# A change to a kernel

A Trainium2 kernel in raw Bass. Each change is traced through the code before it is run; then its result is given, and at the end why.

## The inputs

The reference program's inputs, by name, type and shape:

~~~text
L0_attn_x: float32 [2, 1024, 256]
L0_attn_Wq: float32 [256, 256]
L0_attn_Wk: float32 [256, 256]
L0_attn_Wv: float32 [256, 256]
L0_attn_Wo: float32 [256, 256]
L0_ffn_w_gate_up: float32 [2048, 256]
L0_ffn_w_down: float32 [256, 1024]
L1_attn_Wq: float32 [2048, 256]
L1_attn_Wk: float32 [512, 256]
L1_attn_Wv: float32 [512, 256]
L1_attn_Wo: float32 [256, 2048]
L1_attn_Wkc: float32 [32, 128]
L1_attn_Wgslc: float32 [16, 256]
L1_attn_Wgswa: float32 [16, 256]
L1_ffn_w_gate: float32 [1024, 256]
L1_ffn_w_up: float32 [1024, 256]
L1_ffn_w_down: float32 [256, 1024]
L2_attn_W_in: float32 [256, 4640]
L2_attn_b_in: float32 [4640]
L2_attn_conv_w: float32 [2560, 4]
L2_attn_conv_b: float32 [2560]
L2_attn_A_log: float32 [32]
L2_attn_D_param: float32 [32]
L2_attn_dt_bias: float32 [32]
L2_attn_norm_w: float32 [2048]
L2_attn_W_out: float32 [2048, 256]
L2_attn_b_out: float32 [256]
L2_attn_mup_vector: float32 [4640]
L2_ffn_w1: float32 [704, 256]
L2_ffn_w2: float32 [704, 256]
L2_ffn_w3: float32 [256, 704]
L3_attn_Ws: float32 [256, 32]
L3_attn_Wa: float32 [256, 32]
L3_attn_Wo: float32 [256, 256]
L3_attn_bo: float32 [256]
L3_ffn_router_w: float32 [256, 16]
L3_ffn_W1: float32 [16, 256, 512]
L3_ffn_W2: float32 [16, 512, 256]
~~~

## The kernel

This version passes the check below. Parts that the changes do not touch are left out, as marked.

~~~python
import numpy as np
from contextlib import ExitStack
import concourse.bass as bass
from concourse import mybir
F32 = mybir.dt.float32
U32 = mybir.dt.uint32
ALU = mybir.AluOpType
ACT = mybir.ActivationFunctionType
AX = mybir.AxisListType
T = 2048
NT = 16
D = 256
NEG = -1.0e30
X0, XNT0, CONST0, WA0, WF0, WK0, EX0, END = 0, 4096, 8192, 9216, 22528, 28672, 52000, 53200
class Lane:
    def __init__(self, name, sem):
        self.name, self.sem, self.count, self.seen, self.queue = name, sem, 0, {}, []
    def wait(self, tokens):
        for sem, value in tokens:
            if value > self.seen.get(id(sem), 0):
                self.seen[id(sem)] = value
                self.queue.append(lambda e, s=sem, v=value: e.wait_ge(s, v))
    def __call__(self, f, *tokens, mark=True):
        self.wait(flat(tokens))
        if not mark:
            self.queue.append(f)
            return None
        self.count += 1
        self.queue.append(lambda e, s=self.sem: f(e).then_inc(s, 1))
        return (self.sem, self.count)
    def last(self):
        return (self.sem, self.count)
def flat(tokens):
    for t in tokens:
        if t is None:
            continue
        if isinstance(t, list):
            yield from flat(t)
        else:
            yield t
class Ring:
    def __init__(self, bufs):
        self.bufs, self.free, self.at = bufs, [[] for _ in bufs], -1
    def take(self):
        self.at = (self.at + 1) % len(self.bufs)
        return self.at, self.bufs[self.at], self.free[self.at]
    def done(self, i, *tokens):
        self.free[i] = list(flat(tokens))
class Banks:
    def __init__(self, view, n):
        self.view, self.n, self.free, self.at = view, n, [[] for _ in range(n)], 0
    def take(self, two=True):
        w = 2 if two else 1
        self.at += self.at % w
        i = self.at % self.n
        self.at = i + w
        at = slice(i, i + w)
        return at, self.view[:, i * 512:(i + w) * 512], [self.free[j] for j in range(i, i + w)]
    def done(self, at, *tokens):
        for j in range(at.start, at.stop):
            self.free[j] = list(flat(tokens))
class K:
    def __init__(self, nc, ctx, ins, outs):
        self.nc, self.ins, self.outs = nc, ins, outs
        self.A = ctx.enter_context(nc.sbuf_tensor("arena", [128, END], F32))
        self.PS = ctx.enter_context(nc.psum_tensor("ps", [128, 8, 512], F32))
        mk = lambda n: ctx.enter_context(nc.semaphore(n))
        self.pe = Lane("pe", mk("s_pe"))
        self.act = Lane("act", mk("s_act"))
        self.dve = Lane("dve", mk("s_dve"))
        self.pool = Lane("pool", mk("s_pool"))
        self.sp = Lane("sp", mk("s_sp"))
        self.mk = mk
        self.dsem = {}
    def sb(self, at, *shape):
        n = int(np.prod(shape))
        assert at + n <= END
        v = self.A[:, at:at + n]
        if len(shape) == 2:
            v = v.rearrange("p (a b) -> p a b", a=shape[0])
        elif len(shape) == 3:
            v = v.rearrange("p (a b c) -> p a b c", a=shape[0], b=shape[1])
        return v
    def dma(self, name, out, in_, *tokens, lane=None):
        if name not in self.dsem:
            self.dsem[name] = [self.mk("d_" + name), 0]
        s = self.dsem[name]
        s[1] += 16
        (lane or self.sp)(lambda e, sem=s[0]: e.dma_start(out, in_).then_inc(sem, 16), *tokens, mark=False)
        return (s[0], s[1])
    def barrier(self):
        lanes = [self.pe, self.act, self.dve, self.pool]
        marks = [l.last() for l in lanes]
        for l in lanes + [self.sp]:
            l.wait(marks)
    def consts(self):
        pool, dve = self.pool, self.dve
        self.ident = self.sb(CONST0, 128)
        self.mask = self.sb(CONST0 + 128, 128)
# ... lines 100 to 103 left out
        self.misc = CONST0 + 400
        t0 = pool(lambda e: e.memset(self.ident, 0.0))
        t1 = pool(lambda e: e.memset(self.mask, 0.0))
        pool(lambda e: e.memset(self.ones, 1.0))
        pool(lambda e: e.memset(self.eps, 1e-5))
        pool(lambda e: e.memset(self.zero1, 0.0))
# ... lines 110 to 115 left out
    def norm(self, X, XNT, XN=None):
        pe, act, dve = self.pe, self.act, self.dve
        st = self.sb(WK0, 16, 6)
        mv = self.sb(WK0 + 96, 16, 2)
        sd = self.sb(WK0 + 128, 16)
        tmp = Ring([self.sb(WK0 + 256 + 256 * i, 256) for i in range(4)])
        ps = Ring([self.PS[:, i, :] for i in range(8)])
        for i in range(NT):
            t = dve(lambda e, i=i: e.bn_stats(st[:, i, :], X[:, i, :]))
            t = dve(lambda e, i=i: e.bn_aggr(mv[:, i, :], st[:, i, :]), t)
        t = act(lambda e: e.activation(sd, mv[:, :, 1], ACT.Sqrt, bias=self.eps), t)
        trs = dve(lambda e: e.reciprocal(sd, sd), t)
        tl = []
        tm = self.dve.last()
        for i0 in range(0, NT, 4):
            pend = []
            (b0, p0, f0), (b1, p1, f1) = ps.take(), ps.take()
            for i in range(i0, i0 + 4):
                if XN is None:
                    k, xn, fr = tmp.take()
                else:
                    xn, fr = XN[:, i, :], []
                t = dve(lambda e, i=i, xn=xn: e.tensor_scalar(xn, X[:, i, :], mv[:, i, 0:1], sd[:, i:i + 1],
                                                              ALU.subtract, ALU.mult), trs, tm, fr)
                for c, (p, f) in enumerate(((p0, f0), (p1, f1))):
                    t2 = pe(lambda e, p=p, xn=xn, c=c, j=i - i0: e.transpose(
                        p[:, j * 128:j * 128 + 128], xn[:, c * 128:c * 128 + 128], self.ident), t, f)
                if XN is None:
                    tmp.done(k, t2)
            a = act(lambda e, p=p0, i0=i0: e.activation(XNT[:, 0, i0 * 128:i0 * 128 + 512], p, ACT.Copy), t2)
            b = dve(lambda e, p=p1, i0=i0: e.tensor_copy(XNT[:, 1, i0 * 128:i0 * 128 + 512], p), t2)
            ps.done(b0, a)
            ps.done(b1, b)
            tl += [a, b]
        return tl
    def proj(self, ps, lhsT, rhs, n, nk, *tokens):
        for k in range(nk):
            t = self.pe(lambda e, k=k, a=lhsT(k), b=rhs(k): e.matmul(ps, a, b, start=(k == 0), stop=(k == nk - 1)),
                        *tokens, mark=(k == nk - 1))
        return t
    def project_add(self, X, first, n, ring, lhsT, rhs, nk, *tokens):
        for i in range(0, n, 2):
            pi, p, pf = ring.take()
            for j in range(2):
                t = self.proj(p[:, j * 256:j * 256 + 256], lambda k: lhsT(i + j, k), rhs, 256, nk, pf, *tokens)
            x = X[:, first + i:first + i + 2, :]
            t2 = self.dve(lambda e, p=p, x=x: e.tensor_tensor(x, x, p.rearrange("p (a b) -> p a b", a=2), ALU.add), t)
            ring.done(pi, t2)
        return t
    def ffn(self, X, XNT, nf, wg, wu, wd, rows, gate, work, tw, out_scale=None):
        pe, act, dve = self.pe, self.act, self.dve
        g_r = Ring([self.PS[:, i, :] for i in (0, 1)])
        u_r = Ring([self.PS[:, i, :] for i in (2, 3)])
        d_r = Ring([self.PS[:, i, :] for i in (4, 5, 6, 7)])
        tmp = Ring([self.sb(work + 512 * i, 512) for i in range(3)])
        H = Ring([self.sb(work + 1536 + 512 * nf * i, nf, 512) for i in range(2)])
        def up(tt):
            hi, h, hf = H.take()
            done = []
            tok = slice(tt * 512, tt * 512 + 512)
            for f in range(nf):
                r = rows(f)
                gi, g, gf = g_r.take()
                ui, u, uf = u_r.take()
                tg = self.proj(g[:r, :], lambda k: wg(k, f), lambda k: XNT[:, k, tok], 512, 2, gf, tw)
                tu = self.proj(u[:r, :], lambda k: wu(k, f), lambda k: XNT[:, k, tok], 512, 2, uf, tw)
                ti, s, sf = tmp.take()
                ta = act(lambda e, s=s, g=g, r=r: e.activation(s[:r, :], g[:r, :], gate), tg, sf)
                g_r.done(gi, ta)
                td = dve(lambda e, s=s, u=u, r=r, f=f: e.tensor_tensor(h[:r, f, :], s[:r, :], u[:r, :], ALU.mult),
                         ta, tu, hf)
                u_r.done(ui, td)
                tmp.done(ti, td)
            return tt, hi, h, td
        def down(tt, hi, h, th):
            t = self.project_add(X, tt * 4, 4, d_r, lambda i, k: h[:rows(k), k, i * 128:i * 128 + 128],
                                 lambda k: wd(k)[:rows(k), :], nf, th, tw)
            H.done(hi, t)
        prev = None
        for tt in range(4):
            cur = up(tt)
            if prev:
                down(*prev)
            prev = cur
        down(*prev)
    def attend(self, units, nh, work, score, scale, pscale, pv, rings, npt=4, after=None):
        pe, act, dve, pool = self.pe, self.act, self.dve, self.pool
        s_r, t_r = rings
        PB = [self.sb(work + nh * 1024 * i, nh, 1024) for i in range(2)]
        PTr = Ring([self.sb(work + nh * 2048 + 128 * nh * i, nh * 128) for i in range(npt)])
        small = self.misc
        pfree = [[], []]
        evac = [0]
        def scores(n, u, h):
            qt = u[-1]
            nk = 128 * (qt + 1)
            q, k, tk = score(u, h)
            si, s, sf = s_r.take(nk > 512)
            for c in range(0, nk, 512):
                w = min(512, nk - c)
                t = pe(lambda e, c=c, w=w: e.matmul(s[:, c:c + w], q, k(c, c + w), start=True, stop=True), sf, tk,
                       mark=(c + 512 >= nk))
            if after:
                after(u, h, t)
            t = dve(lambda e: e.tensor_tensor(s[:, nk - 128:nk], s[:, nk - 128:nk], self.mask, ALU.add), t)
            st = self.sb(small + (n % 2) * 32, 4, 8)
            t = dve(lambda e: e.tensor_reduce(st[:, 0, h:h + 1], s[:, :nk], AX.X, ALU.max, negate=True), t,
                    pfree[n % 2])
            if scale != 1.0:
                t = dve(lambda e: e.tensor_scalar(st[:, 0, h:h + 1], st[:, 0, h:h + 1], scale, None, ALU.mult), t)
            P = PB[n % 2]
            t = act(lambda e: e.activation(P[:, h, :nk], s[:, :nk], ACT.Exp, bias=st[:, 0, h:h + 1], scale=scale,
                                           accum_out=st[:, 1, h:h + 1]), t, pfree[n % 2])
            s_r.done(si, t)
            if pscale is not None:
                t = dve(lambda e: e.reciprocal(st[:, 2, h:h + 1], st[:, 1, h:h + 1]), t)
                g = pscale(u, h)
                t = dve(lambda e: e.tensor_tensor(st[:, 3, h:h + 1], st[:, 2, h:h + 1], g, ALU.mult), t)
                t = pool(lambda e: e.tensor_scalar(P[:, h, :nk], P[:, h, :nk], st[:, 3, h:h + 1], 1.0, ALU.mult,
                                                   ALU.mult), t)
            return t
        def blocks(n, u, tp):
            qt = u[-1]
            P = PB[n % 2]
            pts = {}
            def tr(j):
                ti, tp_, tf = t_r.take()
                for h in range(nh):
                    t = pe(lambda e, h=h: e.transpose(tp_[:, h * 128:h * 128 + 128], P[:, h, j * 128:j * 128 + 128],
                                                      self.ident), tp[h], tf, mark=(h == nh - 1))
                pi, PT, pf = PTr.take()
                evac[0] += 1
                w = nh * 128
                if evac[0] % 2:
                    t2 = act(lambda e: e.activation(PT, tp_[:, :w], ACT.Copy), t, pf)
                else:
                    t2 = dve(lambda e: e.tensor_copy(PT, tp_[:, :w]), t, pf)
                t_r.done(ti, t2)
                pts[j] = (pi, PT, t2)
                if j == qt:
                    pfree[n % 2] = [t]
            def mul(j):
                pi, PT, t2 = pts[j]
                t = pv(u, j, PT, t2)
                PTr.done(pi, t)
            steps = [lambda j=j: tr(j) for j in range(qt + 1)]
            out = [steps[0]]
            for j in range(qt + 1):
                if j + 1 <= qt:
                    out.append(steps[j + 1])
                out.append(lambda j=j: mul(j))
            return out
        pending = []
        for n, u in enumerate(units):
            tp = []
            for h in range(nh):
                tp.append(scores(n, u, h))
                share = -(-len(pending) // (nh - h))
                for _ in range(share):
                    pending.pop(0)()
            pending = blocks(n, u, tp)
        while pending:
            pending.pop(0)()
    def layer0(self, X, XNT):
        pe, act, dve, pool = self.pe, self.act, self.dve, self.pool
        I = self.ins
        Wq, Wa, Wb = (self.sb(WA0 + 1024 * i, 2, 512) for i in range(3))
        Wv = self.sb(WA0 + 3072, 2, 256)
        Wo = self.sb(WA0 + 4096, 4, 256)
        Tq, Tc, Ts = (self.sb(WA0 + 5120 + 1024 * i, 1024) for i in range(3))
        tmp = Ring([self.sb(WA0 + 8192 + 512 * i, 512) for i in range(2)])
        Wgu = self.sb(WF0, 2, 2048)
# ... lines 288 to 291 left out
        tf = [self.dma("w_f", Wgu, I["l0_wgu"]), self.dma("w_f", Wd, I["l0_wd"])][-1:]
        self.norm(X, XNT)
        self.barrier()
        Q = self.sb(WK0, 4, 1024)
        Kt = self.sb(WK0 + 4096, 1024)
        V = self.sb(WK0 + 5120, 8, 16, 32)
        aT = self.sb(WK0 + 9216, 4, 1024)
        work = WK0 + 13312
        s_r = Banks(self.PS[:, 0:4, :].rearrange("p a b -> p (a b)"), 4)
        t_r = Ring([self.PS[:, i, :] for i in (4, 5)])
        o_r = Ring([self.PS[:, i, :] for i in (6, 7)])
        nrm = Ring([self.sb(WA0 + 9216 + 256 * i, 2, 128) for i in range(2)])
        t_one = pool(lambda e: e.memset(V[:, :, :, 16:32], 1.0))
        t_zero = pool(lambda e: e.memset(Q, 0.0))
        state = {}
        def make_qk(b, ht):
            free = state.get("qfree")
            done = []
            for tt in range(2):
                tok = slice(b * 1024 + tt * 512, b * 1024 + tt * 512 + 512)
                o = slice(tt * 512, tt * 512 + 512)
                W = slice(ht * 128, ht * 128 + 128)
                si, s, sf = s_r.take()
                ta = self.proj(s[:, 0:512], lambda k: Wa[:, k, W], lambda k: XNT[:, k, tok], 512, 2, sf, tw)
                tb = self.proj(s[:, 512:1024], lambda k: Wb[:, k, W], lambda k: XNT[:, k, tok], 512, 2, sf, tw)
                ti, tm, tf_ = tmp.take()
                t1 = dve(lambda e, s=s, o=o: e.tensor_tensor(Kt[:, o], s[:, 0:512], Tc[:, o], ALU.mult), ta, free)
                t2 = dve(lambda e, s=s, o=o, tm=tm: e.tensor_tensor(tm, s[:, 512:1024], Ts[:, o], ALU.mult), tb, tf_)
                t3 = pool(lambda e, o=o, tm=tm: e.tensor_tensor(Kt[:, o], Kt[:, o], tm, ALU.add), t1, t2)
                s_r.done(si, t2)
                tmp.done(ti, t3)
                si, s, sf = s_r.take(False)
                t = self.proj(s[:, 0:512], lambda k: Wq[:, k, W], lambda k: XNT[:, k, tok], 512, 2, sf, tw)
                for h in range(4):
                    r = slice(32 * h, 32 * h + 32)
                    t4 = dve(lambda e, s=s, o=o, r=r, h=h: e.tensor_tensor(Q[r, h, o], s[r, 0:512], Tq[r, o],
                                                                          ALU.mult), t, t_zero, free)
                s_r.done(si, t4)
                done += [t3, t4]
            state[(b, ht)] = done
        def make_v(b):
            for i in range(8):
                oi, o, of = o_r.take()
                tok = slice(b * 1024 + i * 128, b * 1024 + i * 128 + 128)
                t = self.proj(o[:, 0:256], lambda k: XNT[:, k, tok], lambda k: Wv[:, k, :], 256, 2, of, tw)
                t = act(lambda e, o=o, i=i: e.activation(V[:, i, :, 0:16],
                        o[:, 0:256].rearrange("p (h d) -> p h d", h=16), ACT.Copy), t, state.get("vfree"))
                o_r.done(oi, t)
            state["v"] = t
        cur = {}
        def score(u, h):
            b, ht, qt = u
            if (b, ht) not in state:
                make_qk(b, ht)
            return Q[:, h, qt * 128:qt * 128 + 128], lambda c0, c1: Kt[:, c0:c1], state[(b, ht)]
        def after_score(u, h, t):
            if u[-1] == 7 and h == 3:
                state["qfree"] = t
        def pv(u, j, PT, t2):
            b, ht, qt = u
            if j == 0:
                cur["o"] = o_r.take()
            oi, o, of = cur["o"]
            for h in range(4):
                t = pe(lambda e, h=h: e.matmul(o[32 * h:32 * h + 32, 0:128], V[:, j, ht * 4 + h, :],
                                               PT[:, h * 128:h * 128 + 128], start=(j == 0), stop=(j == qt)),
                       t2, of, state["v"], t_one, mark=(h == 3))
            if j == qt:
                ni, nb, nf = nrm.take()
                m = [16 + i % 16 for i in range(32)]
                ta = dve(lambda e: e.stream_shuffle(nb[:, 0, :], o[:, 0:128], m), t, nf)
                tb = dve(lambda e: e.reciprocal(nb[:, 1, :], nb[:, 0, :]), ta)
                tc = dve(lambda e: e.tensor_tensor(aT[:, ht, qt * 128:qt * 128 + 128], o[:, 0:128], nb[:, 1, :],
                                                   ALU.mult), tb, state.get("afree"))
                nrm.done(ni, tc)
                o_r.done(oi, tc)
                state["a"] = tc
                if qt == 7 and ht == 3:
                    state["vfree"] = t
                    out_proj(b)
            return t
        def out_proj(b):
            t = self.project_add(X, b * 8, 8, o_r, lambda i, k: aT[:, k, i * 128:i * 128 + 128],
                                 lambda k: Wo[:, k, :], 4, state["a"])
            state["afree"] = t
            if b == 0:
                make_v(1)
        make_v(0)
        units = [(b, ht, qt) for b in range(2) for ht in range(4) for qt in range(8)]
        self.attend(units, 4, work, score, 1.0, None, pv, (s_r, t_r), 3, after_score)
        self.barrier()
        self.ffn(X, XNT, 8, lambda k, f: Wgu[:, k, f * 128:f * 128 + 128],
# ... lines 384 to 386 left out
    def layer1(self, X, XNT):
        pe, act, dve, pool = self.pe, self.act, self.dve, self.pool
        I = self.ins
        Wq = self.sb(WA0, 2, 2048)
# ... lines 391 to 402 left out
        self.norm(X, XNT)
        self.barrier()
        Q = self.sb(WK0, 4, 1024)
        Kt = self.sb(WK0 + 4096, 1024)
        V = self.sb(WK0 + 5120, 8, 512)
        aT = self.sb(WK0 + 9216, 4, 1024)
        G = self.sb(WK0 + 13312, 16, 16)
        work = WK0 + 13568
        s_r = Banks(self.PS[:, 0:4, :].rearrange("p a b -> p (a b)"), 4)
        t_r = Ring([self.PS[:, i, :] for i in (4, 5)])
        o_r = Ring([self.PS[:, i, :] for i in (6, 7)])
        state, cur = {}, {}
        sg = self.sb(work, 16, 32)
        for i in range(NT):
            oi, o, of = o_r.take()
            t = self.proj(o[:, 0:32], lambda k: XNT[:, k, i * 128:i * 128 + 128], lambda k: Wg[:, k, :], 32, 2, of, tw)
            t = act(lambda e, o=o, i=i: e.activation(sg[:, i, :], o[:, 0:32], ACT.Sigmoid), t)
            o_r.done(oi, t)
        tg = dve(lambda e: e.tensor_tensor(G, sg[:, :, 0:16], sg[:, :, 16:32], ALU.add), t)
        state["sg"] = tg
        act.wait([tg])
        def rotate(W, dst, b, tt, *free):
            tok = slice(b * 1024 + tt * 512, b * 1024 + tt * 512 + 512)
            o = slice(tt * 512, tt * 512 + 512)
            si, s, sf = s_r.take(False)
            t = self.proj(s[:, 0:512], W, lambda k: XNT[:, k, tok], 512, 2, sf, tw)
            ti, tm, tf_ = tmp.take()
            t1 = dve(lambda e: e.tensor_tensor(dst[:, o], s[:, 0:512], Tc[:, o], ALU.mult), t, *free)
            dve(lambda e: e.tensor_tensor(tm[0:64, :], s[64:128, 0:512], Ts[64:128, o], ALU.mult), t, tf_)
            t2 = dve(lambda e: e.tensor_tensor(tm[64:128, :], s[0:64, 0:512], Ts[0:64, o], ALU.mult), t, tf_)
            t3 = pool(lambda e: e.tensor_tensor(dst[:, o], dst[:, o], tm, ALU.add), t1, t2)
            s_r.done(si, t2)
            tmp.done(ti, t3)
            return t3
        def make_qk(b, g):
            free = state.get("qfree")
            done = []
            for tt in range(2):
                done.append(rotate(lambda k: Wk[:, k, g * 128:g * 128 + 128], Kt, b, tt, free))
                for h in range(4):
                    c = (g * 4 + h) * 128
                    done.append(rotate(lambda k: Wq[:, k, c:c + 128], Q[:, h, :], b, tt, free))
            state[(b, g)] = done
        def make_v(b):
            for i in range(8):
                oi, o, of = o_r.take()
                tok = slice(b * 1024 + i * 128, b * 1024 + i * 128 + 128)
                t = self.proj(o, lambda k: XNT[:, k, tok], lambda k: Wv[:, k, :], 512, 2, of, tw)
                t = act(lambda e, o=o, i=i: e.activation(V[:, i, :], o, ACT.Copy), t, state.get("vfree"))
                o_r.done(oi, t)
            state["v"] = t
        def score(u, h):
            b, g, qt = u
            if (b, g) not in state:
                make_qk(b, g)
            return Q[:, h, qt * 128:qt * 128 + 128], lambda c0, c1: Kt[:, c0:c1], state[(b, g)]
        def after_score(u, h, t):
            if u[-1] == 7 and h == 3:
                state["qfree"] = t
        def pv(u, j, PT, t2):
            b, g, qt = u
            if j == 0:
                cur["o"] = o_r.take()
            oi, o, of = cur["o"]
            t = pe(lambda e: e.matmul(o, V[:, j, g * 128:g * 128 + 128], PT, start=(j == 0), stop=(j == qt)),
                   t2, of, state["v"])
            if j == qt:
                dst = aT[:, :, qt * 128:qt * 128 + 128]
                ta = act(lambda e: e.activation(dst, o.rearrange("p (h q) -> p h q", h=4), ACT.Copy), t,
                         state.get("afree"))
                o_r.done(oi, ta)
                state["a"] = ta
                if qt == 7:
                    if g == 3:
                        state["vfree"] = t
                    out_proj(b, g)
            return t
        def out_proj(b, g):
            t = self.project_add(X, b * 8, 8, o_r, lambda i, k: aT[:, k, i * 128:i * 128 + 128],
                                 lambda k: Wo[:, g * 4 + k, :], 4, state["a"])
            state["afree"] = t
            if (b, g) == (0, 3):
                make_v(1)
        make_v(0)
        units = [(b, g, qt) for b in range(2) for g in range(4) for qt in range(8)]
        self.attend(units, 4, work, score, float(np.float32(1.0) / np.sqrt(np.float32(128.0))),
                    lambda u, h: G[:, u[0] * 8 + u[2], u[1] * 4 + h:u[1] * 4 + h + 1], pv, (s_r, t_r), 3, after_score)
        self.barrier()
        self.ffn(X, XNT, 8, lambda k, f: Wgu[:, k, f * 128:f * 128 + 128],
                 lambda k, f: Wgu[:, k, 1024 + f * 128:1024 + f * 128 + 128], lambda k: Wd[:, k, :],
                 lambda f: 128, ACT.Silu, WK0, tf)
        self.barrier()
    def layer2(self, X, XNT):
        pe, act, dve, pool = self.pe, self.act, self.dve, self.pool
        I = self.ins
        Win = self.sb(WA0, 2, 4640)
# ... lines 499 to 516 left out
        for i in range(4):
            pool(lambda e, i=i: e.tensor_copy(ident4[:, i * 128:i * 128 + 128], self.ident))
        for i in range(NT):
            tx = pool(lambda e, i=i: e.tensor_tensor(X[:, i, :], X[:, i, :], bout, ALU.add), tw, dve.last())
        tbm = dve(lambda e: e.tensor_tensor(bm, bin_, mup, ALU.mult), tw)
        self.barrier()
        BC = self.sb(WK0, 4, 1024)
        BT = self.sb(WK0 + 4096, 8, 256)
        RAW = self.sb(WK0 + 6144, 2, 1032)
        XC = self.sb(WK0 + 8208, 2, 1024)
        XD = self.sb(WK0 + 10256, 8, 256)
        LT = self.sb(WK0 + 12304, 4, 8, 128)
        Y = self.sb(WK0 + 16400, 2, 1024)
        CP = self.sb(WK0 + 18448, 1024)
        R = self.sb(WK0 + 19472, 2048)
# ... lines 532 to 543 left out
        W = [self.sb(WK0 + 512 * i, 16, 32) for i in range(6)]
# ... lines 545 to 563 left out
        t2 = dve(lambda e: e.tensor_scalar(W[0], W[0], 0.0, None, ALU.max), tv)
# ... lines 565 to 583 left out
        def raw(col, tile, slot, b, *free):
            for tt in range(2):
                tok = slice(b * 1024 + tt * 512, b * 1024 + tt * 512 + 512)
                ai, p, af = aR.take()
                t = self.proj(p, lambda k: Win[:, k, col:col + 128], lambda k: XNT[:, k, tok], 512, 2, af)
                t = act(lambda e, p=p, tt=tt: e.activation(RAW[:, slot, 3 + tt * 512:3 + tt * 512 + 512], p,
                        ACT.Identity, scale=mup[:, tile:tile + 1], bias=bm[:, tile:tile + 1]), t, *free)
                aR.done(ai, t)
            return t
        def conv(slot, ct, dst, t, *free):
            t = dve(lambda e: e.tensor_scalar(dst, RAW[:, slot, 0:1024], cw[:, ct * 4:ct * 4 + 1], None, ALU.mult), t,
                    *free)
            for k in range(1, 4):
                t = dve(lambda e, k=k: e.scalar_tensor_tensor(dst, RAW[:, slot, k:k + 1024],
                        cw[:, ct * 4 + k:ct * 4 + k + 1], dst, ALU.mult, ALU.add), t)
            return t, act(lambda e: e.activation(dst, dst, ACT.Silu, bias=cb[:, ct:ct + 1]), t)
# ... lines 600 to 762 left out
        st = self.sb(WK0, 8)
        tmp = self.sb(WK0 + 512, 1408)
        ps = Ring([self.PS[:, i, :] for i in (0, 1)])
# ... lines 766 to 782 left out
        self.barrier()
        r = lambda f: 64 if f == 5 else 128
        self.ffn(X, XNT, 6, lambda k, f: W12[:, k, f * 128:f * 128 + r(f)],
                 lambda k, f: W12[:, k, 704 + f * 128:704 + f * 128 + r(f)], lambda k: W3[:, k, :],
                 r, ACT.Sigmoid, WK0, tf)
        self.barrier()
    def layer3(self, X, XNT):
        pe, act, dve, pool = self.pe, self.act, self.dve, self.pool
        I = self.ins
        Wsa = self.sb(WA0, 2, 64)
# ... lines 793 to 795 left out
        XN = self.sb(WA0 + 1024, 16, 256)
        QT, KT = self.sb(WA0 + 5120, 2048), self.sb(WA0 + 7168, 2048)
# ... lines 798 to 802 left out
        def load(e):
            i, w1, free = E1.take()
            self.dma(f"e{i}", w1, I["l3_w1"][:, e], free)
            te[e] = (i, w1, E2[i], self.dma(f"e{i}", E2[i], I["l3_w2"][:, e], free))
        for e in range(3):
            load(e)
        self.norm(X, XNT, XN)
        for i in range(NT):
            pool(lambda e, i=i: e.tensor_tensor(X[:, i, :], X[:, i, :], bo, ALU.add), tw, dve.last())
        self.barrier()
        s_r = Banks(self.PS[:, 0:4, :].rearrange("p a b -> p (a b)"), 4)
        t_r = Ring([self.PS[:, i, :] for i in (4, 5)])
        o_r = Ring([self.PS[:, i, :] for i in (6, 7)])
        LG = self.sb(WK0, 16, 16)
        M8 = self.sb(WK0 + 256, 16, 8)
        I8 = self.sb(WK0 + 384, 16, 8)
        IF = self.sb(WK0 + 512, 16, 2)
        PR = self.sb(WK0 + 544, 16, 2)
        io = self.sb(WK0 + 576, 16)
        C = self.sb(WK0 + 1024, 16, 16)
        C2 = self.sb(WK0 + 1280, 16, 16)
        oi, o, of = o_r.take()
        for i in range(NT):
            t = self.proj(o[:, i * 16:i * 16 + 16], lambda k: XNT[:, k, i * 128:i * 128 + 128], lambda k: Wr[:, k, :],
                          16, 2, of, tw)
        t = dve(lambda e: e.tensor_copy(LG, o[:, 0:256].rearrange("p (a b) -> p a b", a=16)), t)
        o_r.done(oi, t)
        tio = pool(lambda e: e.iota(io, pattern=[[1, 16]], base=0, channel_multiplier=0,
                                    allow_small_or_imprecise_dtypes=True))
        for i in range(NT):
            t1 = dve(lambda e, i=i: e.max(M8[:, i, :], LG[:, i, :]), t)
            t2 = dve(lambda e, i=i: e.max_index(I8[:, i, :].bitcast(U32), M8[:, i, :], LG[:, i, :]), t1)
        ti = dve(lambda e: e.tensor_copy(IF, I8[:, :, 0:2].bitcast(U32)), t2)
        t = dve(lambda e: e.tensor_tensor(PR[:, :, 1], M8[:, :, 1], M8[:, :, 0], ALU.subtract), t1)
        tx = act(lambda e: e.activation(PR[:, :, 1], PR[:, :, 1], ACT.Exp), t)
        t = dve(lambda e: e.tensor_scalar(PR[:, :, 0], PR[:, :, 1], 1.0, None, ALU.add), tx)
        t = dve(lambda e: e.reciprocal(PR[:, :, 0], PR[:, :, 0]), t)
        tp = dve(lambda e: e.tensor_tensor(PR[:, :, 1], PR[:, :, 1], PR[:, :, 0], ALU.mult), t)
        w3 = [128, 16, 16]
        iob = io.unsqueeze(1).broadcast_to(w3)
        tt_ = []
        for n, c in enumerate((C, C2)):
            t = dve(lambda e, n=n, c=c: e.tensor_tensor(c, iob, IF[:, :, n:n + 1].broadcast_to(w3), ALU.is_equal),
                    ti, tio)
            t = dve(lambda e, n=n, c=c: e.tensor_tensor(c, c, PR[:, :, n:n + 1].broadcast_to(w3), ALU.mult), t, tp)
            tt_.append(t)
        tC = dve(lambda e: e.tensor_tensor(C, C, C2, ALU.add), tt_)
        tq = []
        for tt in range(4):
            si, s, sf = s_r.take()
            k5 = slice(tt * 512, tt * 512 + 512)
            t = self.proj(s[0:64, 0:512], lambda k: Wsa[:, k, :], lambda k: XNT[:, k, k5], 512, 2, sf)
            t1 = act(lambda e, s=s, k5=k5: e.activation(QT[0:32, k5], s[0:32, 0:512], ACT.Copy), t)
            t2 = act(lambda e, s=s, k5=k5: e.activation(KT[0:32, k5], s[32:64, 0:512], ACT.Copy), t)
            s_r.done(si, t2)
            tq.append(t2)
        work = WK0 + 2048
        nb = Ring([self.sb(WK0 + 8192 + 512 * i, 512) for i in range(2)])
        cur = {}
        def score(u, h):
            b, qt = u
            o = b * 1024
            return (QT[0:32, o + qt * 128:o + qt * 128 + 128], lambda c0, c1: KT[0:32, o + c0:o + c1], tq)
        def pv(u, j, PT, t2):
            b, qt = u
            if j == 0:
                cur["o"] = o_r.take()
            oi, o, of = cur["o"]
            t = pe(lambda e: e.matmul(o[:, 0:256], PT, XN[:, b * 8 + j, :], start=(j == 0), stop=(j == qt)), t2, of)
            if j == qt:
                st = self.sb(self.misc + (qt % 2) * 32, 4, 8)
                ni, n, nf = nb.take()
                tr = dve(lambda e: e.reciprocal(st[:, 2, 0:1], st[:, 1, 0:1]), t)
                ta = dve(lambda e: e.tensor_scalar(n[:, 0:256], o[:, 0:256], st[:, 2, 0:1], None, ALU.mult), tr, nf)
                o_r.done(oi, ta)
                oi, o, of = o_r.take()
                for c in range(2):
                    tb = pe(lambda e, c=c, o=o: e.transpose(o[:, c * 128:c * 128 + 128], n[:, c * 128:c * 128 + 128],
                                                            self.ident), ta, of)
                tc = act(lambda e, o=o: e.activation(n[:, 256:512], o[:, 0:256], ACT.Copy), tb)
                o_r.done(oi, tc)
                oi, o, of = o_r.take()
                td = self.proj(o[:, 0:256], lambda k: n[:, 256 + k * 128:384 + k * 128], lambda k: Wo[:, k, :], 256, 2,
                               of, tc)
                nb.done(ni, td)
                x = X[:, b * 8 + qt, :]
                tf = dve(lambda e, o=o: e.tensor_tensor(x, x, o[:, 0:256], ALU.add), td)
                o_r.done(oi, tf)
            return t
        units = [(b, qt) for b in range(2) for qt in range(8)]
        self.attend(units, 1, work, score, float(np.float32(1.0 / np.sqrt(32))), None, pv, (s_r, t_r), 4)
        self.barrier()
        self.experts(X, XNT, C, te, load, E1)
    def experts(self, X, XNT, C, te, load, E1):
        pe, act, dve = self.pe, self.act, self.dve
        g_r = Ring([self.PS[:, i, :] for i in range(4)])
        d_r = Ring([self.PS[:, i, :] for i in range(4, 8)])
        H = Ring([self.sb(WK0 + 2048 + 2048 * i, 4, 512) for i in range(3)])
        def up(e_, tt):
            i, w1, w2, tw = te[e_]
            hi, h, hf = H.take()
            tok = slice(tt * 512, tt * 512 + 512)
            ta = []
            for f in range(4):
                gi, g, gf = g_r.take()
                t = self.proj(g, lambda k: w1[:, k, f * 128:f * 128 + 128], lambda k: XNT[:, k, tok], 512, 2, gf, tw)
                t = act(lambda e, g=g, f=f: e.activation(h[:, f, :], g, ACT.Silu), t, hf)
                g_r.done(gi, t)
                ta.append(t)
            return e_, tt, hi, h, ta
        def down(e_, tt, hi, h, ta):
            i, w1, w2, tw = te[e_]
            for j in range(0, 4, 2):
                di, d, df = d_r.take()
                for m in range(2):
                    t = self.proj(d[:, m * 256:m * 256 + 256],
                                  lambda k: h[:, k, (j + m) * 128:(j + m) * 128 + 128], lambda k: w2[:, k, :], 256, 4,
                                  df, ta)
                for m in range(2):
                    x = tt * 4 + j + m
                    t2 = dve(lambda e, d=d, m=m, x=x: e.scalar_tensor_tensor(X[:, x, :], d[:, m * 256:m * 256 + 256],
                             C[:, x, e_:e_ + 1], X[:, x, :], ALU.mult, ALU.add), t)
                d_r.done(di, t2)
            H.done(hi, t)
            if tt == 3 and e_ + 3 < 16:
                E1.done(i, t)
                load(e_ + 3)
        prev = None
        for e_ in range(16):
            for tt in range(4):
                cur = up(e_, tt)
                if prev:
                    down(*prev)
                prev = cur
        down(*prev)
def build(nc, ins, outs, first=0, layers=4):
    with ExitStack() as ctx:
        k = K(nc, ctx, ins, outs)
        block = ctx.enter_context(nc.Block())
        X = k.sb(X0, 16, 256)
        XNT = k.sb(XNT0, 2, 2048)
# ... lines 944 to 952 left out
        def _(e):
            for f in k.sp.queue:
                f(e)
        @block.tensor
        def _(e):
            for f in k.pe.queue:
                f(e)
        @block.scalar
        def _(e):
            for f in k.act.queue:
                f(e)
        @block.vector
        def _(e):
            for f in k.dve.queue:
                f(e)
        @block.gpsimd
        def _(e):
            for f in k.pool.queue:
                f(e)
def kmajor(w):
    k, n = w.shape
    return np.ascontiguousarray(w.reshape(k // 128, 128, n).transpose(1, 0, 2))
def rope(n, d):
    inv = (np.float32(1.0) / np.power(np.float32(10000.0), np.arange(d // 2, dtype=np.float32) / np.float32(d // 2)))
    ang = np.arange(n, dtype=np.float32)[:, None] * inv.astype(np.float32)[None, :]
    return np.cos(ang).T.astype(np.float32), np.sin(ang).T.astype(np.float32)
def layout(i):
# ... lines 980 to 995 left out
    a["l0_tq"] = np.tile(np.concatenate([c, c, -s, s]) * q, (4, 1))
    a["l0_tc"] = np.tile(np.concatenate([c, c, c, c]), (4, 1))
    a["l0_ts"] = np.tile(np.concatenate([-s, s, -s, s]), (4, 1))
# ... lines 999 to 1031 left out
def kernel(**inputs):
    import concourse.bacc as bacc
    from concourse.bass_utils import run_bass_kernel_spmd as run
    arrays = layout({k: np.asarray(v) for k, v in inputs.items()})
    arrays = {k: np.ascontiguousarray(v) for k, v in arrays.items()}
    nc = bacc.Bacc("TRN2", target_bir_lowering=False, num_devices=1)
    ins = {k: nc.dram_tensor(k, v.shape, mybir.dt.from_np(v.dtype), kind="ExternalInput").ap()
           for k, v in arrays.items()}
    outs = {"out": nc.dram_tensor("out", (128, 16, 256), F32, kind="ExternalOutput").ap()}
    build(nc, ins, outs)
    r = run(nc, [arrays], core_ids=[0]).results[0]["out"]
    return np.ascontiguousarray(r.reshape(128, 16, 256).transpose(1, 0, 2)).reshape(2, 1024, 256)
~~~

## The check

Each version is built for the chip and then run in the instruction-level simulator with its race detector on. The run must end, and the outputs must be finite and agree with the reference within bounds. A version can fail by a data race, a semaphore race, a deadlock, NaN or inf, wrong values, a read of memory that it has not written, or a refusal by the build. The simulator fills memory that was never written with NaN and refuses most reads of bytes that still belong to an earlier tile. The race detector takes semaphore waits and drains, with what follows from them, as order. Queue order serves between TensorE's matmuls and transposes, except in the row-tile case below; on another engine it does not order a compute instruction's write after an earlier compute instruction's read, whatever the distance. It also counts as data races, when nothing orders them, two engines on one PSUM bank and 32-partition quadrant, reads included; two matmuls from different row tiles of one tiling mode into one bank and quadrant; and two Pool instructions in which different Q7 cores both read or both write the same 16 partitions, the cores being counted from each operand's start partition. A wait on an engine's compute instruction covers its earlier compute instructions. Most reads of SBUF or PSUM bytes last written under another tensor's name are refused, padding included.

## Change 1, to the kernel above

~~~diff
--- before.py
+++ after.py
@@ -72,6 +72,7 @@
         self.sp = Lane("sp", mk("s_sp"))
         self.mk = mk
         self.dsem = {}
+        self.later = []
     def sb(self, at, *shape):
         n = int(np.prod(shape))
         assert at + n <= END
@@ -148,6 +149,10 @@
             ps.done(b1, b)
             tl += [a, b]
         return tl
+    def flush(self):
+        for f in self.later:
+            f()
+        self.later = []
     def proj(self, ps, lhsT, rhs, n, nk, *tokens):
         for k in range(nk):
             t = self.pe(lambda e, k=k, a=lhsT(k), b=rhs(k): e.matmul(ps, a, b, start=(k == 0), stop=(k == nk - 1)),
@@ -227,13 +232,15 @@
             t = act(lambda e: e.activation(P[:, h, :nk], s[:, :nk], ACT.Exp, bias=st[:, 0, h:h + 1], scale=scale,
                                            accum_out=st[:, 1, h:h + 1]), t, pfree[n % 2])
             s_r.done(si, t)
-            if pscale is not None:
+            if pscale is None:
+                return lambda: t
+            def finish(t=t):
                 t = dve(lambda e: e.reciprocal(st[:, 2, h:h + 1], st[:, 1, h:h + 1]), t)
-                g = pscale(u, h)
-                t = dve(lambda e: e.tensor_tensor(st[:, 3, h:h + 1], st[:, 2, h:h + 1], g, ALU.mult), t)
-                t = pool(lambda e: e.tensor_scalar(P[:, h, :nk], P[:, h, :nk], st[:, 3, h:h + 1], 1.0, ALU.mult,
-                                                   ALU.mult), t)
-            return t
+                t = dve(lambda e: e.tensor_tensor(st[:, 3, h:h + 1], g, st[:, 2, h:h + 1], ALU.mult), t)
+                return (dve if h == nh - 1 else pool)(lambda e: e.tensor_scalar(
+                    P[:, h, :nk], P[:, h, :nk], st[:, 3, h:h + 1], 1.0, ALU.mult, ALU.mult), t)
+            g = pscale(u, h)
+            return finish
         def blocks(n, u, tp):
             qt = u[-1]
             P = PB[n % 2]
@@ -259,23 +266,32 @@
                 t = pv(u, j, PT, t2)
                 PTr.done(pi, t)
             steps = [lambda j=j: tr(j) for j in range(qt + 1)]
-            out = [steps[0]]
+            out = steps[:2]
             for j in range(qt + 1):
-                if j + 1 <= qt:
-                    out.append(steps[j + 1])
+                out += steps[j + 2:j + 3]
                 out.append(lambda j=j: mul(j))
             return out
-        pending = []
+        rest, ready, fin = [], [], lambda: None
         for n, u in enumerate(units):
             tp = []
             for h in range(nh):
-                tp.append(scores(n, u, h))
-                share = -(-len(pending) // (nh - h))
-                for _ in range(share):
-                    pending.pop(0)()
-            pending = blocks(n, u, tp)
-        while pending:
-            pending.pop(0)()
+                nxt = scores(n, u, h)
+                fin()
+                self.flush()
+                fin = lambda nxt=nxt, tp=tp: tp.append(nxt())
+                if h == 0:
+                    for f in rest:
+                        f()
+                    k = min(2, len(ready) // 2) if nh > 1 else 0
+                    now, rest = ready[:len(ready) - k], ready[len(ready) - k:]
+                if h > 0 or nh == 1:
+                    for _ in range(-(-len(now) // max(nh - h, 1))):
+                        now.pop(0)()
+            ready = blocks(n, u, tp)
+        fin()
+        for f in rest + ready:
+            f()
+        self.flush()
     def layer0(self, X, XNT):
         pe, act, dve, pool = self.pe, self.act, self.dve, self.pool
         I = self.ins
@@ -298,8 +314,8 @@
         aT = self.sb(WK0 + 9216, 4, 1024)
         work = WK0 + 13312
         s_r = Banks(self.PS[:, 0:4, :].rearrange("p a b -> p (a b)"), 4)
-        t_r = Ring([self.PS[:, i, :] for i in (4, 5)])
-        o_r = Ring([self.PS[:, i, :] for i in (6, 7)])
+        t_r = Ring([self.PS[:, i, :] for i in (4, 5, 6)])
+        o_r = Ring([self.PS[:, 7, :]])
         nrm = Ring([self.sb(WA0 + 9216 + 256 * i, 2, 128) for i in range(2)])
         t_one = pool(lambda e: e.memset(V[:, :, :, 16:32], 1.0))
         t_zero = pool(lambda e: e.memset(Q, 0.0))
@@ -331,12 +347,12 @@
             state[(b, ht)] = done
         def make_v(b):
             for i in range(8):
-                oi, o, of = o_r.take()
+                oi, o, of = t_r.take()
                 tok = slice(b * 1024 + i * 128, b * 1024 + i * 128 + 128)
                 t = self.proj(o[:, 0:256], lambda k: XNT[:, k, tok], lambda k: Wv[:, k, :], 256, 2, of, tw)
                 t = act(lambda e, o=o, i=i: e.activation(V[:, i, :, 0:16],
                         o[:, 0:256].rearrange("p (h d) -> p h d", h=16), ACT.Copy), t, state.get("vfree"))
-                o_r.done(oi, t)
+                t_r.done(oi, t)
             state["v"] = t
         cur = {}
         def score(u, h):
@@ -357,21 +373,24 @@
                                                PT[:, h * 128:h * 128 + 128], start=(j == 0), stop=(j == qt)),
                        t2, of, state["v"], t_one, mark=(h == 3))
             if j == qt:
-                ni, nb, nf = nrm.take()
-                m = [16 + i % 16 for i in range(32)]
-                ta = dve(lambda e: e.stream_shuffle(nb[:, 0, :], o[:, 0:128], m), t, nf)
-                tb = dve(lambda e: e.reciprocal(nb[:, 1, :], nb[:, 0, :]), ta)
-                tc = dve(lambda e: e.tensor_tensor(aT[:, ht, qt * 128:qt * 128 + 128], o[:, 0:128], nb[:, 1, :],
-                                                   ALU.mult), tb, state.get("afree"))
-                nrm.done(ni, tc)
-                o_r.done(oi, tc)
-                state["a"] = tc
+                def normalise():
+                    ni, nb, nf = nrm.take()
+                    m = [16 + i % 16 for i in range(32)]
+                    ta = dve(lambda e: e.stream_shuffle(nb[:, 0, :], o[:, 0:128], m), t, nf)
+                    tb = dve(lambda e: e.reciprocal(nb[:, 1, :], nb[:, 0, :]), ta)
+                    tc = dve(lambda e: e.tensor_tensor(aT[:, ht, qt * 128:qt * 128 + 128], o[:, 0:128], nb[:, 1, :],
+                                                       ALU.mult), tb, state.get("afree"))
+                    nrm.done(ni, tc)
+                    o_r.done(oi, tc)
+                    state["a"] = tc
+                self.later.append(normalise)
                 if qt == 7 and ht == 3:
+                    self.flush()
                     state["vfree"] = t
                     out_proj(b)
             return t
         def out_proj(b):
-            t = self.project_add(X, b * 8, 8, o_r, lambda i, k: aT[:, k, i * 128:i * 128 + 128],
+            t = self.project_add(X, b * 8, 8, t_r, lambda i, k: aT[:, k, i * 128:i * 128 + 128],
                                  lambda k: Wo[:, k, :], 4, state["a"])
             state["afree"] = t
             if b == 0:
@@ -409,18 +428,19 @@
         G = self.sb(WK0 + 13312, 16, 16)
         work = WK0 + 13568
         s_r = Banks(self.PS[:, 0:4, :].rearrange("p a b -> p (a b)"), 4)
-        t_r = Ring([self.PS[:, i, :] for i in (4, 5)])
-        o_r = Ring([self.PS[:, i, :] for i in (6, 7)])
+        t_r = Ring([self.PS[:, i, :] for i in (4, 5, 6)])
+        o_r = Ring([self.PS[:, 7, :]])
         state, cur = {}, {}
         sg = self.sb(work, 16, 32)
         for i in range(NT):
-            oi, o, of = o_r.take()
+            oi, o, of = t_r.take()
             t = self.proj(o[:, 0:32], lambda k: XNT[:, k, i * 128:i * 128 + 128], lambda k: Wg[:, k, :], 32, 2, of, tw)
             t = act(lambda e, o=o, i=i: e.activation(sg[:, i, :], o[:, 0:32], ACT.Sigmoid), t)
-            o_r.done(oi, t)
+            t_r.done(oi, t)
         tg = dve(lambda e: e.tensor_tensor(G, sg[:, :, 0:16], sg[:, :, 16:32], ALU.add), t)
         state["sg"] = tg
         act.wait([tg])
+        scale = float(np.float32(1.0) / np.sqrt(np.float32(128.0)))
         def rotate(W, dst, b, tt, *free):
             tok = slice(b * 1024 + tt * 512, b * 1024 + tt * 512 + 512)
             o = slice(tt * 512, tt * 512 + 512)
@@ -439,17 +459,20 @@
             done = []
             for tt in range(2):
                 done.append(rotate(lambda k: Wk[:, k, g * 128:g * 128 + 128], Kt, b, tt, free))
+                o = slice(tt * 512, tt * 512 + 512)
+                done.append(pool(lambda e, o=o: e.tensor_scalar(Kt[:, o], Kt[:, o], scale, 1.0, ALU.mult, ALU.mult),
+                                 done[-1]))
                 for h in range(4):
                     c = (g * 4 + h) * 128
                     done.append(rotate(lambda k: Wq[:, k, c:c + 128], Q[:, h, :], b, tt, free))
             state[(b, g)] = done
         def make_v(b):
             for i in range(8):
-                oi, o, of = o_r.take()
+                oi, o, of = t_r.take()
                 tok = slice(b * 1024 + i * 128, b * 1024 + i * 128 + 128)
                 t = self.proj(o, lambda k: XNT[:, k, tok], lambda k: Wv[:, k, :], 512, 2, of, tw)
                 t = act(lambda e, o=o, i=i: e.activation(V[:, i, :], o, ACT.Copy), t, state.get("vfree"))
-                o_r.done(oi, t)
+                t_r.done(oi, t)
             state["v"] = t
         def score(u, h):
             b, g, qt = u
@@ -478,14 +501,14 @@
                     out_proj(b, g)
             return t
         def out_proj(b, g):
-            t = self.project_add(X, b * 8, 8, o_r, lambda i, k: aT[:, k, i * 128:i * 128 + 128],
+            t = self.project_add(X, b * 8, 8, t_r, lambda i, k: aT[:, k, i * 128:i * 128 + 128],
                                  lambda k: Wo[:, g * 4 + k, :], 4, state["a"])
             state["afree"] = t
             if (b, g) == (0, 3):
                 make_v(1)
         make_v(0)
         units = [(b, g, qt) for b in range(2) for g in range(4) for qt in range(8)]
-        self.attend(units, 4, work, score, float(np.float32(1.0) / np.sqrt(np.float32(128.0))),
+        self.attend(units, 4, work, score, 1.0,
                     lambda u, h: G[:, u[0] * 8 + u[2], u[1] * 4 + h:u[1] * 4 + h + 1], pv, (s_r, t_r), 3, after_score)
         self.barrier()
         self.ffn(X, XNT, 8, lambda k, f: Wgu[:, k, f * 128:f * 128 + 128],
@@ -811,8 +834,8 @@
             pool(lambda e, i=i: e.tensor_tensor(X[:, i, :], X[:, i, :], bo, ALU.add), tw, dve.last())
         self.barrier()
         s_r = Banks(self.PS[:, 0:4, :].rearrange("p a b -> p (a b)"), 4)
-        t_r = Ring([self.PS[:, i, :] for i in (4, 5)])
-        o_r = Ring([self.PS[:, i, :] for i in (6, 7)])
+        t_r = Ring([self.PS[:, i, :] for i in (4, 5, 6)])
+        o_r = Ring([self.PS[:, 7, :]])
         LG = self.sb(WK0, 16, 16)
         M8 = self.sb(WK0 + 256, 16, 8)
         I8 = self.sb(WK0 + 384, 16, 8)
@@ -853,7 +876,8 @@
             k5 = slice(tt * 512, tt * 512 + 512)
             t = self.proj(s[0:64, 0:512], lambda k: Wsa[:, k, :], lambda k: XNT[:, k, k5], 512, 2, sf)
             t1 = act(lambda e, s=s, k5=k5: e.activation(QT[0:32, k5], s[0:32, 0:512], ACT.Copy), t)
-            t2 = act(lambda e, s=s, k5=k5: e.activation(KT[0:32, k5], s[32:64, 0:512], ACT.Copy), t)
+            t2 = act(lambda e, s=s, k5=k5: e.activation(KT[0:32, k5], s[32:64, 0:512], ACT.Copy,
+                                                        scale=float(np.float32(1.0 / np.sqrt(32)))), t)
             s_r.done(si, t2)
             tq.append(t2)
         work = WK0 + 2048
@@ -890,7 +914,7 @@
                 o_r.done(oi, tf)
             return t
         units = [(b, qt) for b in range(2) for qt in range(8)]
-        self.attend(units, 1, work, score, float(np.float32(1.0 / np.sqrt(32))), None, pv, (s_r, t_r), 4)
+        self.attend(units, 1, work, score, 1.0, None, pv, (s_r, t_r), 4)
         self.barrier()
         self.experts(X, XNT, C, te, load, E1)
     def experts(self, X, XNT, C, te, load, E1):
~~~

### Trace

1. The diff in order.
- `K.__init__`, `flush`: a list `self.later`, run and emptied by `flush`.
- `scores`: returns a closure; reciprocal, gate multiply and P scaling move into `finish`. The scaling is on DVE for h = 3, on Pool otherwise.
- `blocks`: two transposes run ahead of `mul` instead of one.
- `attend` driver: lists `rest`, `ready`, `now`; up to two last steps of a unit spill into the next iteration; new tail.
- layer0: `t_r` = banks 4, 5, 6; `o_r` = bank 7 alone; `make_v`, `out_proj` take from `t_r`; the normalisation is deferred to `later`.
- layer1: same banks; gate, `make_v`, `out_proj` on `t_r`; `Kt` scaled on Pool; scale 1.0.
- layer3: same banks; scale folded into the KT copy; scale 1.0.

2. Closures in `scores`. `return lambda: t` captures the final Exp token, which is never rebound. `finish(t=t)` binds early, and `g` is assigned before `finish` is ever called. Stats use `misc + (n % 2) * 32`; `finish` for (n, 3) is issued after `scores(n+1, 0)`, which has the other parity. Unit n+2 writes `st` after `pfree[n % 2]`, a PE transpose that waited for `tp[h]`, the scaling. Closed.

3. Does `tr` index `tp` before it is full? For nh = 4, `tp_n[3]` is appended by `fin()` at (n+1, h=0). Pops of `now` begin at h = 1. For nh = 1 the `fin()` precedes the pops in the same trip. Closed by `if h > 0 or nh == 1`.

4. The step list. For qt = 7: tr0, tr1, tr2, mul0, tr3, mul1, ..., tr7, mul5, mul6, mul7. With k = 2, `rest` = mul6, mul7. qt = 1: tr0, tr1, mul0, mul1, `rest` = mul0, mul1. qt = 0: tr0, mul0, k = min(2, 1) = 1, `rest` = mul0. Every `tr` is in `now`, so `pfree[n % 2] = [t]` is set in iteration n+1, before `scores(n+2, 0)`. Closed.

5. PT ring with 3 slots in layers 0 and 1. tr0, tr1, tr2 take slots 0, 1, 2; mul0 sets the free token of slot 0; tr3 takes slot 0 with it. A unit's `rest` runs before the next unit's first `tr`, so its free tokens are already fresh. Closed by `PTr.done(pi, t)`.

6. Bank 7 in layer0, inside the loop. With one buffer, `o_r.take()` at j = 0 returns the tokens of the last `o_r.done`. That call now sits inside `normalise`. Middle trip, iteration n+1: at h = 0, `flush()`, then `rest` of unit n-1 runs mul(qt), which appends its normalise. At h = 1, `flush()` issues it and sets free[0] = tc. Only then does `now`, with mul0 of unit n, start popping. Closed in the loop by the `self.flush()` ahead of the pops.

7. Bank 7 in layer0, at the tail. Units are 64, n = 0..63; unit 62 is (1, 3, 6), unit 63 is (1, 3, 7). Iteration 63: h = 0 runs `rest` of unit 61, giving `later` = [norm61]; h = 1 flushes it, free[0] = tc61. `now` takes all but two steps of unit 62, and `rest` = mul5, mul6 of unit 62. After the loop:
`for f in rest + ready:`
`    f()`
`self.flush()`
No flush stands between `rest` and `ready`. Mul6 of unit 62 appends norm62. The flush in `pv` needs `qt == 7 and ht == 3`; qt is 6, so it is skipped. Then tr0, tr1, tr2, mul0 of unit 63 follow, and mul0 calls `o_r.take()`, getting bank 7 with free[0] = tc61.

8. Is anything else holding mul0 of unit 63 behind norm62? Its tokens are `t2` (evacuation of tr0), `of` (tc61), `state["v"]`, `t_one`. norm62 is not yet in the DVE queue; it enters at mul7 of unit 63, when `pv` runs `self.flush()` with `later` = [norm62, norm63]. No PE instruction of unit 63 up to mul7 can wait on it. So mul0 of unit 63 with `start=(j == 0)` overwrites bank 7 with no wait on the read of unit 62's result.

9. How do norm62's reads stand against the later matmuls? norm62's `stream_shuffle` waits for unit 62's last matmul and for `nf`. Earlier DVE evacuations, of tr6 or tr7 of unit 63, waited on those transposes. The PE queue is ..., tr7, mul5, mul6, mul7. At most DVE has observed PE through tr7. The matmuls of mul5, mul6 and mul7 write bank 7, all four 32-partition groups (`o[32 * h:32 * h + 32, 0:128]`), and norm62 reads `o[:, 0:128]` there. Neither side waits on the other: an unordered PE write and DVE read of one bank and the same columns. The Trainium skill's PSUM page says two engines on one bank and quadrant at once raise a collision and calls for semaphore guarding by bank and quadrant. norm62 would also take unit 63's partial sums for unit 62's attention output, so its values are wrong as well.

10. Other layer0 places. `out_proj(0)` at mul7 of unit 31 flushes norm31 first, then reads `state["a"]`. `make_v(1)` follows it, in iteration 33, before any `pv` of unit 32, which comes in iteration 34. `vfree` covers the last read of V. `project_add` on `t_r` keeps free tokens. Closed.

11. Layer1: `pv` calls `o_r.done(oi, ta)` at once, so one bank is safe, at the tail too. The added Pool scaling of `Kt` waits on `done[-1]` and its token is in `state[(b, g)]`, awaited by PE; its SBUF operands and float scalars are legal. `sg` in `work` is read by `tg` before `act.wait([tg])`. Closed.

12. Layer3: each take of bank 7 in `pv` follows a `done` (the router logits' copy first, then ta, tc, tf in turn). The late-bound `o` in the matmul lambda is the same bank throughout. With nh = 1, k = 0, so no `rest`. KT scaling equals the former scale, as the mask of -1e30 (`NEG`) stays dominating. Mask construction is partly left out; the scale change does not rest on it.

13. Weighing. One fault: at the end of layer0's attention, unit 63 takes bank 7 before unit 62's deferred `normalise` registered its release. It is fixed in queue contents, so present on every schedule. The unordered access is met before outputs are compared; wrong values come second. No cycle of waits appears. The forecast is a data race on PSUM bank 7.

Verdict before the run: it fails with a data race (chance of passing: 4 in 100).

### Result

The version failed with a data race.

~~~text
PsumBankConflict: PSUM bank conflict (core 0): DVE READ(ps) and the earlier PE WRITE(ps) both use PSUM bank 7, partitions 0-31, and nothing orders them: the earlier instruction is PE instruction #2873 and engine DVE is only synchronized with PE instructions through #2868.
Prior Instruction I-3644 :  PE Matmult wait:S[s_act]>=421 out=[dt.float32@ps_set+3584:[[4096, 32], [1, 128]]] in=[dt.float32@arena_set+50688:[[53200, 128], [1, 128]], dt.float32@arena_set+37248:[[53200, 128], [1, 32]]] start_tensor_calc=False stop_tensor_calc=False tile_size=(128, 32) tile_position=(0, 0) 
Current Instruction I-18844 : DVE StreamShuffle out=[dt.float32@arena_set+18432:[[53200, 128], [1, 128]]] in=[dt.float32@ps_set+3584:[[4096, 128], [1, 128]]] mask=(16, 17, 18, 19, 20, 21, 22, 23, 24, 25, 26, 27, 28, 29, 30, 31, 16, 17, 18, 19, 20, 21, 22, 23, 24, 25, 26, 27, 28, 29, 30, 31)  update:S[s_dve]++1
~~~

## Trying a fix

Steps 7 to 9 found this. The shuffle writes `arena_set+18432`, `nrm` slot 0, so it is unit 62's. PE #2873 reads `V` at 37248 and waits `s_act` 421: unit 63's mul6, h = 0. #2868 ends tr7, so nothing orders that write against the read.

~~~diff
--- before.py
+++ after.py
@@ -290,5 +290,8 @@
             ready = blocks(n, u, tp)
         fin()
-        for f in rest + ready:
+        for f in rest:
+            f()
+        self.flush()
+        for f in ready:
             f()
         self.flush()
~~~

The new `flush` issues unit 62's normalisation before unit 63's steps, so `o_r.take()` at its mul0 returns that `tc`. The matmul then waits for the last read of bank 7. The normalisation waits only for matmuls already queued, so no cycle arises. Layers 1 and 3 leave `later` empty and behave as before. The remaining risk is a fault in the later layers that this stop hid; their tokens recount as complete. Chance of passing: 90 in 100.

The patched version passed the check.

The run confirms that the missing flush was the fault and that nothing behind it fails the check; the patched version was not run on a chip. The patch cures it. Unit 63's first product now waits for unit 62's normalisation; with one bank the two must not overlap. A flush before `o_r.take()` in layer0's `pv` would also do. The forecast's "waits only for matmuls already queued" is false: the shuffle also takes `nf`, a DVE token.

## Why change 1 failed

The rule is that two engines on one PSUM bank and quadrant need order between them; it comes from the message and the Trainium skill's PSUM page. Before the change the normalisation stood inline in `pv`, so its `o_r.done(oi, tc)` ran before any later take of the bank.

A chip would be harmed (not run). The DVE evacuation of tr7, queued ahead of the shuffle, waits for its transposes, and PE order puts products 0 to 4 of unit 63 before them. The shuffle therefore reads the wrong unit's sums, and a collision is possible besides.

The trace in hindsight. The forecast of the failing run was right. Step 7 decided it by finding no flush between `rest` and `ready`; steps 8 and 9 followed bank 7 to the unordered pair. The result settles step 9's "tr6 or tr7": evacuation 288 of layer0 is even, so DVE does tr7. Step 9's second fault, wrong sums for unit 62, has the same origin and is gone in the patched version, where the normalisation is queued before bank 7 is taken again.

To carry over. When a change defers the code that registers a buffer's release, check that it is flushed before every later take of that buffer, in the loop's tail as well as its body, above all when the ring shrinks to one buffer.
